# Attention phase: the per-head projection moved earlier in the scalar, tensor and vector engine bodies, with the first projection trip peeled

A Trainium2 kernel in raw Bass, reviewed for correctness before it was run.

## The reference

~~~python
import numpy as np
import jax
import jax.numpy as jnp
def _softmax(x, axis=-1):
    return jax.nn.softmax(x, axis=axis)
def _gelu(x):
    return jax.nn.gelu(x, approximate=True)
def _silu(x):
    return jax.nn.silu(x)
def _sigmoid(x):
    return jax.nn.sigmoid(x)
def _layernorm(x, axis=-1, eps=1e-05):
    m = jnp.mean(x, axis=axis, keepdims=True)
    v = jnp.var(x, axis=axis, keepdims=True)
    return (x - m) / jnp.sqrt(v + eps)
def _scatter_add(tgt, idx, src, axis=0):
    return tgt.at[idx].add(src)
def _segment_sum(src, seg, n):
    return jax.ops.segment_sum(src, seg, n)
kernel_name = 'mk_decoder_postln_d1_seqx_r4_c6f8db'
def setup_inputs(seed: int=0):
    np.random.seed(seed)
    _w = jnp.asarray
    def _rec_inputs():
        import jax
        import jax.numpy as jnp
        _rk = jax.random.key(seed)
        x = 7.22e-05 + 1 * jax.random.normal(jax.random.fold_in(_rk, 1), (1, 2048, 256), jnp.float32)
        _lenS = 2048 - jax.random.randint(jax.random.fold_in(_rk, 7), (1,), 0, max(1, 2048 // 4) + 1, jnp.int32)
        _lenS2 = 1601 - jax.random.randint(jax.random.fold_in(_rk, 8), (1,), 0, max(1, 1601 // 4) + 1, jnp.int32)
        _ctx_1024P = jax.random.normal(jax.random.fold_in(_rk, 11), (1, 16, 256), jnp.float32)
        _ctx_1024c = jax.random.dirichlet(jax.random.fold_in(_rk, 511), 0.3 * jnp.ones((16,), jnp.float32), (1, 1601))
        _ctx_1024t = jnp.einsum('bsk,bkd->bsd', _ctx_1024c, _ctx_1024P)
        _ctx_1024t = _ctx_1024t * jax.lax.rsqrt(jnp.mean(jnp.square(_ctx_1024t)) + 1e-12) * 0.953939
        ctx_1024 = 4.13588e-05 + 0.999923 * (_ctx_1024t + 0.3 * jax.random.normal(jax.random.fold_in(_rk, 611), (1, 1601, 256), jnp.float32))
        return (x, ctx_1024)
    x, ctx_1024 = _rec_inputs()
    def _L0_attn_setup():
        import jax, jax.numpy as jnp
        import numpy as np
        HEADS = 16
        DIM_HEAD = 64
        T_MAX = DIM_HEAD
        def _cope(q, sim, pos_emb):
            G = jax.nn.sigmoid(sim)
            P = jnp.flip(jnp.cumsum(jnp.flip(G, axis=-1), axis=-1), axis=-1)
            P = jnp.minimum(P, T_MAX - 1)
            P_floor = jnp.floor(P)
            P_ceil_i = jnp.ceil(P).astype(jnp.int32)
            P_floor_i = P_floor.astype(jnp.int32)
            E = jnp.einsum('bnc,ct->bnt', q, pos_emb)
            E_ceil = jnp.take_along_axis(E, P_ceil_i, axis=-1)
            E_floor = jnp.take_along_axis(E, P_floor_i, axis=-1)
            w = P - P_floor
            return w * E_ceil + (1.0 - w) * E_floor
        key = jax.random.key(seed)
        ks = jax.random.split(key, 6)
        B, N, D = (1, 512, 256)
        inner = HEADS * DIM_HEAD
        return {'x': jax.random.normal(ks[0], (B, N, D), dtype=jnp.float32), 'Wq': jax.random.normal(ks[1], (D, inner), dtype=jnp.float32) * 0.02, 'Wkv': jax.random.normal(ks[2], (D, 2 * inner), dtype=jnp.float32) * 0.02, 'Wout': jax.random.normal(ks[3], (inner, D), dtype=jnp.float32) * 0.02, 'b_out': jnp.zeros((D,), dtype=jnp.float32), 'pos_emb': jax.random.normal(ks[4], (DIM_HEAD, T_MAX), dtype=jnp.float32) * 0.02}
    _L0_attn_all = _L0_attn_setup()
    _L0_attn_in = {k: v for k, v in _L0_attn_all.items() if k in ('Wq', 'Wkv', 'Wout', 'b_out', 'pos_emb')}
    del _L0_attn_all
    def _L0_xattn_setup():
        import jax, jax.numpy as jnp
        import numpy as np
        DIM = 256
        key = jax.random.key(seed)
        ks = jax.random.split(key, 10)
        B, SQ, SKV, D = (4, 512, 512, DIM)
        s = 1.0 / np.sqrt(D)
        return {'query': jax.random.normal(ks[0], (B, SQ, D), dtype=jnp.float32), 'key_value': jax.random.normal(ks[1], (B, SKV, D), dtype=jnp.float32), 'Wq': jax.random.normal(ks[2], (D, D), dtype=jnp.float32) * s, 'bq': jnp.zeros((D,), dtype=jnp.float32), 'Wk': jax.random.normal(ks[3], (D, D), dtype=jnp.float32) * s, 'bk': jnp.zeros((D,), dtype=jnp.float32), 'Wv': jax.random.normal(ks[4], (D, D), dtype=jnp.float32) * s, 'bv': jnp.zeros((D,), dtype=jnp.float32), 'Wo': jax.random.normal(ks[5], (D, D), dtype=jnp.float32) * s, 'bo': jnp.zeros((D,), dtype=jnp.float32)}
    _L0_xattn_all = _L0_xattn_setup()
    _L0_xattn_in = {k: v for k, v in _L0_xattn_all.items() if k in ('Wq', 'bq', 'Wk', 'bk', 'Wv', 'bv', 'Wo', 'bo')}
    del _L0_xattn_all
    def _L0_ffn_setup():
        import jax, jax.numpy as jnp
        import numpy as np
        D_MODEL, D_FF, RANK = (256, 1024, 64)
        B, S = (4, 1024)
        key = jax.random.key(seed)
        ks = jax.random.split(key, 7)
        return {'x': jax.random.normal(ks[0], (B, S, D_MODEL), dtype=jnp.float32), 'U1': jax.random.normal(ks[1], (D_MODEL, RANK), dtype=jnp.float32) * 0.02, 'V1': jax.random.normal(ks[2], (RANK, D_FF), dtype=jnp.float32) * 0.02, 'b1': jnp.zeros((D_FF,), dtype=jnp.float32), 'U2': jax.random.normal(ks[3], (D_FF, RANK), dtype=jnp.float32) * 0.02, 'V2': jax.random.normal(ks[4], (RANK, D_MODEL), dtype=jnp.float32) * 0.02, 'b2': jnp.zeros((D_MODEL,), dtype=jnp.float32)}
    _L0_ffn_all = _L0_ffn_setup()
    _L0_ffn_in = {k: v for k, v in _L0_ffn_all.items() if k in ('U1', 'V1', 'b1', 'U2', 'V2', 'b2')}
    del _L0_ffn_all
    return {'x': x, 'ctx_1024': ctx_1024, 'L0_attn_Wq': _L0_attn_in['Wq'], 'L0_attn_Wkv': _L0_attn_in['Wkv'], 'L0_attn_Wout': _L0_attn_in['Wout'], 'L0_attn_b_out': _L0_attn_in['b_out'], 'L0_attn_pos_emb': _L0_attn_in['pos_emb'], 'L0_xattn_Wq': _L0_xattn_in['Wq'], 'L0_xattn_bq': _L0_xattn_in['bq'], 'L0_xattn_Wk': _L0_xattn_in['Wk'], 'L0_xattn_bk': _L0_xattn_in['bk'], 'L0_xattn_Wv': _L0_xattn_in['Wv'], 'L0_xattn_bv': _L0_xattn_in['bv'], 'L0_xattn_Wo': _L0_xattn_in['Wo'], 'L0_xattn_bo': _L0_xattn_in['bo'], 'L0_ffn_U1': _L0_ffn_in['U1'], 'L0_ffn_V1': _L0_ffn_in['V1'], 'L0_ffn_b1': _L0_ffn_in['b1'], 'L0_ffn_U2': _L0_ffn_in['U2'], 'L0_ffn_V2': _L0_ffn_in['V2'], 'L0_ffn_b2': _L0_ffn_in['b2']}
def reference(x, ctx_1024, L0_attn_Wq, L0_attn_Wkv, L0_attn_Wout, L0_attn_b_out, L0_attn_pos_emb, L0_xattn_Wq, L0_xattn_bq, L0_xattn_Wk, L0_xattn_bk, L0_xattn_Wv, L0_xattn_bv, L0_xattn_Wo, L0_xattn_bo, L0_ffn_U1, L0_ffn_V1, L0_ffn_b1, L0_ffn_U2, L0_ffn_V2, L0_ffn_b2):
    import jax
    import jax.numpy as jnp
    def _L0_attn_ref(x, Wq, Wkv, Wout, b_out, pos_emb):
        import jax, jax.numpy as jnp
        import numpy as np
        HEADS = 16
        DIM_HEAD = 64
        T_MAX = DIM_HEAD
        def _cope(q, sim, pos_emb):
            G = jax.nn.sigmoid(sim)
            P = jnp.flip(jnp.cumsum(jnp.flip(G, axis=-1), axis=-1), axis=-1)
            P = jnp.minimum(P, T_MAX - 1)
            P_floor = jnp.floor(P)
            P_ceil_i = jnp.ceil(P).astype(jnp.int32)
            P_floor_i = P_floor.astype(jnp.int32)
            E = jnp.einsum('bnc,ct->bnt', q, pos_emb)
            E_ceil = jnp.take_along_axis(E, P_ceil_i, axis=-1)
            E_floor = jnp.take_along_axis(E, P_floor_i, axis=-1)
            w = P - P_floor
            return w * E_ceil + (1.0 - w) * E_floor
        B, N, D = x.shape
        h, d = (HEADS, DIM_HEAD)
        scale = d ** (-0.5)
        q = x @ Wq
        kv = x @ Wkv
        k, v = jnp.split(kv, 2, axis=-1)
        def to_heads(t):
            return t.reshape(B, N, h, d).transpose(0, 2, 1, 3).reshape(B * h, N, d)
        q, k, v = (to_heads(q), to_heads(k), to_heads(v))
        sim = jnp.einsum('bid,bjd->bij', q, k) * scale
        sim = sim + _cope(q, sim, pos_emb)
        attn = jax.nn.softmax(sim, axis=-1)
        out = jnp.einsum('bij,bjd->bid', attn, v)
        out = out.reshape(B, h, N, d).transpose(0, 2, 1, 3).reshape(B, N, h * d)
        return out @ Wout + b_out
    def _L0_xattn_ref(query, key_value, Wq, bq, Wk, bk, Wv, bv, Wo, bo):
        import jax, jax.numpy as jnp
        import numpy as np
        DIM = 256
        Q = jnp.einsum('bsd,de->bse', query, Wq) + bq
        K = jnp.einsum('btd,de->bte', key_value, Wk) + bk
        V = jnp.einsum('btd,de->bte', key_value, Wv) + bv
        scores = jnp.einsum('bse,bte->bst', Q, K)
        attn = jax.nn.softmax(scores, axis=-1)
        ctx = jnp.einsum('bst,bte->bse', attn, V)
        return jnp.einsum('bse,ef->bsf', ctx, Wo) + bo
    def _L0_ffn_ref(x, U1, V1, b1, U2, V2, b2):
        import jax, jax.numpy as jnp
        import numpy as np
        D_MODEL, D_FF, RANK = (256, 1024, 64)
        B, S = (4, 1024)
        P = jnp.einsum('bsd,dr->bsr', x, U1)
        H = jax.nn.gelu(jnp.einsum('bsr,rf->bsf', P, V1) + b1)
        Q = jnp.einsum('bsf,fr->bsr', H, U2)
        return jnp.einsum('bsr,rd->bsd', Q, V2) + b2
    x = _layernorm(x + _L0_attn_ref(x, L0_attn_Wq, L0_attn_Wkv, L0_attn_Wout, L0_attn_b_out, L0_attn_pos_emb), axis=-1)
    x = _layernorm(x + _L0_xattn_ref(x, ctx_1024, L0_xattn_Wq, L0_xattn_bq, L0_xattn_Wk, L0_xattn_bk, L0_xattn_Wv, L0_xattn_bv, L0_xattn_Wo, L0_xattn_bo), axis=-1)
    x = _layernorm(x + _L0_ffn_ref(x, L0_ffn_U1, L0_ffn_V1, L0_ffn_b1, L0_ffn_U2, L0_ffn_V2, L0_ffn_b2), axis=-1)
    return x
_drawn_inputs = setup_inputs
def setup_inputs(seed=0):
    import zlib
    import numpy as np
    out = dict(_drawn_inputs(seed))
    spreads = {'L0_attn_b_out': (0.0, 0.1),
     'L0_xattn_bq': (0.0, 0.1),
     'L0_xattn_bk': (0.0, 2.0),
     'L0_xattn_bv': (0.0, 0.1),
     'L0_xattn_bo': (0.0, 0.1),
     'L0_ffn_b1': (0.0, 0.8),
     'L0_ffn_b2': (0.0, 0.8)}
    factors = {'L0_attn_Wq': 8.0,
     'L0_attn_Wkv': 5.681,
     'L0_attn_Wout': 8.0,
     'L0_attn_pos_emb': 8.0,
     'L0_ffn_U1': 8.0,
     'L0_ffn_V1': 8.0,
     'L0_ffn_U2': 8.0,
     'L0_ffn_V2': 8.0}
    for name, (base, spread) in spreads.items():
        noise = np.random.default_rng([zlib.crc32(name.encode()), seed]).standard_normal(out[name].shape)
        drawn = base * np.exp(spread * noise) if base else spread * noise
        out[name] = jnp.asarray(drawn.astype(out[name].dtype))
    for name, factor in factors.items():
        out[name] = (out[name] * factor).astype(out[name].dtype)
    return out
~~~

## The kernel before

This version passed the check below.

Parts that the change does not touch are left out, as marked.

~~~python
import concourse.bass as bass
from concourse import mybir
from contextlib import ExitStack
F32 = mybir.dt.float32
F32R = mybir.dt.float32r
I16 = mybir.dt.int16
I32 = mybir.dt.int32
ALU = mybir.AluOpType
ACT = mybir.ActivationFunctionType
AX = mybir.AxisListType
N, D = 2048, 256
H, C, T = 16, 64, 64
P = 128
NT = N // P
DC = D // P
BANK = 512
PAIRS = NT // 2
G = H * PAIRS
STEP = N // PAIRS
W = 176
BITS = 8
VW = C + 1
RND2 = 1.5 * 2.0 ** 24
TAIL = N - W
SATURATED = 2.0 * T - 3.0
SLOTS0 = 8 + 2 * PAIRS - 4
SLOTS = 10
LASTP = G - PAIRS
# ... lines 29 to 35 left out
def attention(nc, A):
    x, Wq, Wkv, pos = A["x"], A["L0_attn_Wq"], A["L0_attn_Wkv"], A["L0_attn_pos_emb"]
    ident, attn, satmin, started, waited = A["ident"], A["attn"], A["satmin"], A["ident_ready"], A["waited"]
    with ExitStack() as ctx:
        def sb(name, shape, dt=F32):
            return ctx.enter_context(nc.sbuf_tensor(name, shape, dt))
        def pb(name, shape, dt=F32):
            return ctx.enter_context(nc.psum_tensor(name, shape, dt))
        def sem(name):
            return ctx.enter_context(nc.semaphore(name))
# ... lines 46 to 53 left out
        V = sb("V", [P, 2, NT, VW])
# ... lines 55 to 92 left out
        xv_in = sem("xv_in")
        k_moved = sem("k_moved")
        far_in = sem("far_in")
        now_in = sem("now_in")
# ... lines 97 to 117 left out
        UNIT = 5
        CH = 8 + BITS + (BITS - 1) + 2
        @block.sync
        def _(sp):
# ... lines 122 to 139 left out
            def move_k(s):
                h, b = s // PAIRS, (s + 7) % PAIRS
                at = bass.ds(b * STEP, STEP)
                sp.dma_start(k_hi[0:C, h % 2, at].bitcast(F32), k_hi[C:P, h % 2, at].bitcast(F32)).then_inc(k_moved, 16)
                sp.dma_start(k_lo[0:C, h % 2, at].bitcast(F32), k_lo[C:P, h % 2, at].bitcast(F32)).then_inc(k_moved, 16)
                sp.dma_start(q2[C:P, h % 2, at].bitcast(F32), stage[0:C, :].bitcast(F32)).then_inc(k_moved, 16)
            weights(0)
            sp.wait_ge(slot_out, 8)
            load_xv(0)
            with sp.Fori(0, PAIRS) as s:
                wait_apart(sp, lo_done, s + 1, waited)
                move_k(s)
                wait_apart(sp, slot_full, s * 2 + 10, waited)
                load_xv(s + 1)
            weights(1)
            sp.wait_ge(k_moved, PAIRS * 48)
            load_far(0)
            load_now(0)
            sp.wait_ge(near_full, 1)
            load_far(1)
            def body(g, late=False, proj=True, far=True, now=True):
                base = slots_before(g, late)
                if far:
                    wait_apart(sp, near_full, g + 2, waited)
                    wait_apart(sp, k_moved, G * 48 if late else g * 48 + PAIRS * 48, waited)
                    load_far(g + 2)
                if proj:
                    wait_apart(sp, lo_done, g + (PAIRS + 1), waited)
                    move_k(g + PAIRS)
                    wait_apart(sp, slot_full, base + 6, waited)
                    load_xv(g + 1)
                if now:
                    wait_apart(sp, bank_full, g * 8 + 8, waited)
                    load_now(g + 1)
            with sp.Fori(0, LASTP // PAIRS - 1) as h:
                with sp.Fori(0, PAIRS) as t:
                    body(h * PAIRS + t)
                weights(h + 2)
            with sp.Fori(LASTP - PAIRS, LASTP) as g:
                body(g)
            with sp.Fori(LASTP, G - 2) as g:
                body(g, late=True, proj=False)
            body(G - 2, late=True, proj=False, far=False)
        @block.gpsimd
        def _(pool):
            nc.gpsimd.memset(V[:, :, :, C:VW], 1.0).then_inc(consts, 1)
            pool.wait_ge(consts, 1)
            nc.gpsimd.iota(rampi[:, :, :], [[0, 2], [-2, W]], base=2 * (W - 1),
                           channel_multiplier=0).then_inc(consts, 1)
            def body(c):
                pool.wait_ge(scanned, c * CH + CH)
                nc.gpsimd.tensor_tensor(prod[:, :, 1:W], frac[:, :, 1:W], z[:, 1, :, 1:W],
                                        ALU.mult).then_inc(prod_done, 1)
            with pool.Fori(0, G) as c:
                body(c)
        @block.scalar
        def _(act):
            for s in range(8):
                act.wait_ge(slot_full, s + 1)
                nc.scalar.activation(xT[:, s // 4, (s % 4) * BANK:(s % 4 + 1) * BANK], ring[s % 2][:, :],
                                     ACT.Copy).then_inc(slot_out, 1)
            act.wait_ge(consts, 1)
            act.wait_ge(dve_consts, 3)
            def project(s, base, k):
                h, b = s // PAIRS, (s + 7) % PAIRS
                act.wait_ge(slot_full, base + k + 1)
                at = bass.ds(b * STEP, STEP)
                nc.scalar.activation(q2[0:C, h % 2, at], ring[k % 2][0:C, 0:STEP], ACT.Copy, scale=C ** -0.5)
                nc.scalar.activation(k_hi[C:P, h % 2, at], ring[k % 2][C:P, 0:STEP], ACT.Copy)\
                    .then_inc(hi_done, 1)
                act.wait_ge(slot_full, base + k + 2)
                nc.scalar.activation(V[:, h % 2, bass.ds((s % PAIRS) * 2, 2), 0:C],
                                     ring[(k + 1) % 2][:, 0:2 * C].rearrange("p (t c) -> p t c", c=C),
                                     ACT.Copy).then_inc(slot_out, 2)
            def near_copy(c):
                act.wait_ge(near_full, c + 1)
                nc.scalar.activation(tanh[:, :, :],
                                     near[:, 2 * T:2 * T + 2 * W].rearrange("p (i w) -> p i w", w=W),
                                     ACT.Tanh, scale=0.5).then_inc(near_out, 1)
                nc.scalar.activation(z[:, 0, :, W - T:W],
                                     near[:, 0:2 * T].rearrange("p (i w) -> p i w", w=T),
                                     ACT.Copy).then_inc(near_out, 1)
            with act.Fori(0, PAIRS) as s:
                project(s, 8 + s * 2, 0)
            near_copy(0)
            act.wait_ge(scanned, 2)
            act.wait_ge(corr_done, 1)
            near_copy(1)
            def transposed(u, base, k):
                for s in range(4):
                    act.wait_ge(slot_full, base + k + s + 1)
                    nc.scalar.activation(probsT[:, u, 4 * s:4 * s + 4, :],
                                         ring[(k + s) % 2][:, :].rearrange("p (t q) -> p t q", q=P),
                                         ACT.Copy).then_inc(slot_out, 1)
            def exps(g, u):
                act.wait_ge(bias_ready, g * 2 + u + 1)
                for half in range(2):
                    cols = slice(half * 2 * BANK, (half + 1) * 2 * BANK)
                    nc.scalar.activation(probs[:, u, cols], Sc[:, cols], ACT.Exp,
                                         bias=nbias[:, u:u + 1]).then_inc(exp_done, 1)
            def body(g, late=False, first=False, proj=True, far=True):
                base = slots_before(g, late)
                k = 4
                if not first:
                    transposed(1, base, 0)
                exps(g, 0)
                if proj:
                    project(g + PAIRS, base, k)
                    k += 2
                transposed(0, base, k)
                exps(g, 1)
                if far:
                    act.wait_ge(corr_done, g + 2)
                    near_copy(g + 2)
            body(0, first=True)
            with act.Fori(1, LASTP) as g:
                body(g)
            with act.Fori(LASTP, G - 2) as g:
                body(g, late=True, proj=False)
            body(G - 2, late=True, proj=False, far=False)
            body(G - 1, late=True, proj=False, far=False)
            transposed(1, slots_before(G, True), 0)
        @block.tensor
        def _(pe):
            pe.wait_ge(started, 2)
            pe.wait_ge(x_in, 16)
            for s in range(8):
                if s >= 2:
                    pe.wait_ge(slot_out, s - 1)
                for j in range(4):
                    last = nc.tensor.transpose(ring[s % 2][:, j * P:(j + 1) * P],
                                               xs[:, (s % 4) * 4 + j, (s // 4) * P:(s // 4 + 1) * P],
                                               ident[:, :])
                last.then_inc(slot_full, 1)
            def project(s, base, k, weights_at):
                b = (s + 7) % PAIRS
                pe.wait_ge(w_in, weights_at)
                if k == 0:
                    wait_apart(pe, lo_done, s, waited)
                pe.wait_ge(slot_out, base + k - 1)
                for c in range(DC):
                    last = nc.tensor.matmul(ring[k % 2][:, 0:STEP], wqk[:, c, :],
                                            xT[:, c, bass.ds(b * STEP, STEP)],
                                            start=c == 0, stop=c == DC - 1)
                last.then_inc(slot_full, 1)
                pe.wait_ge(xv_in, s * 16 + 16)
                pe.wait_ge(slot_out, base + k)
                for i in range(2):
                    for c in range(DC):
                        last = nc.tensor.matmul(ring[(k + 1) % 2][:, i * C:(i + 1) * C],
                                                xv[:, c, i * P:(i + 1) * P], wv[:, c, :],
                                                start=c == 0, stop=c == DC - 1)
                last.then_inc(slot_full, 1)
            def window(c):
                h = c // PAIRS
                pe.wait_ge(far_in, c * 16 + 16)
                for i in range(2):
                    q = q_far[:, i * P:(i + 1) * P]
                    nc.tensor.matmul(E_of(i), q, table_hi[:, :], start=True, stop=False)
                    nc.tensor.matmul(E_of(i), q, table_lo[:, :], start=False, stop=True)
                    nc.tensor.matmul(win_of(i), q, k_hi[:, h % 2, TAIL:N], start=True, stop=False)
                    last = nc.tensor.matmul(win_of(i), q, k_lo[:, h % 2, TAIL:N], start=False, stop=True)
                last.then_inc(near_full, 1)
            pe.wait_ge(slot_out, 8)
            with pe.Fori(0, PAIRS) as s:
                project(s, 8 + s * 2, 0, 48)
            pe.wait_ge(tabled, 3)
            pe.wait_ge(k_moved, PAIRS * 48)
            window(0)
            pe.wait_ge(near_out, 2)
            window(1)
            BANKS = [0, 1, 3, 2]
            def logits(g, u, n):
                h, b = g // PAIRS, BANKS[n]
                for part, k in enumerate((k_hi, k_lo)):
                    last = nc.tensor.matmul(Sc[:, b * BANK:(b + 1) * BANK], q_now[:, u * P:(u + 1) * P],
                                            k[:, h % 2, b * BANK:(b + 1) * BANK],
                                            start=part == 0, stop=part == 1)
                last.then_inc(bank_full, 1)
            def transposes(u, base, k, s):
                pe.wait_ge(slot_out, base + k + s - 1)
                for j in range(4):
                    last = nc.tensor.transpose(ring[(k + s) % 2][:, j * P:(j + 1) * P],
                                               probs[:, u, (4 * s + j) * P:(4 * s + j + 1) * P], ident[:, :])
                last.then_inc(slot_full, 1)
            def outputs(g, u, base, k, wait_read=True):
                h = g // PAIRS
                if wait_read:
                    pe.wait_ge(out_read, g * 2 + u)
                for t in range(NT):
                    if t % 4 == 0:
                        pe.wait_ge(slot_out, base + k + t // 4 + 1)
                    last = nc.tensor.matmul(out[:, 0:VW], probsT[:, u, t, :], V[:, h % 2, t, :],
                                            start=t == 0, stop=t == NT - 1)
                last.then_inc(out_full, 1)
            def body(g, late=False, first=False, proj=True, far=True):
                base = slots_before(g, late)
                k = 4
                pe.wait_ge(now_in, g * 16 + 16)
                wait_apart(pe, k_moved, (g // PAIRS) * (PAIRS * 48) + PAIRS * 48, waited)
                for n in range(4):
                    if not first and n in (0, 2):
                        wait_apart(pe, exp_done, g * 4 - 1 + n // 2, waited)
                    logits(g, 0, n)
                    if not first:
                        transposes(1, base, 0, n)
                if not first:
                    outputs(g - 1, 1, base, 0)
                if proj:
                    project(g + PAIRS, base, k, (g // PAIRS) * 48 + 96)
                    k += 2
                for n in range(4):
                    if n in (0, 2):
                        wait_apart(pe, exp_done, g * 4 + 1 + n // 2, waited)
                    logits(g, 1, n)
                    if n == 0:
                        pe.wait_ge(exp_done, g * 4 + 2)
                        if proj:
                            wait_apart(pe, lo_done, g + (PAIRS + 1), waited)
                    transposes(0, base, k, n)
                outputs(g, 0, base, k, wait_read=not first)
                if far:
                    pe.wait_ge(near_out, g * 2 + 4)
                    window(g + 2)
            body(0, first=True)
            with pe.Fori(1, LASTP) as g:
                body(g)
            with pe.Fori(LASTP, G - 2) as g:
                body(g, late=True, proj=False)
            body(G - 2, late=True, proj=False, far=False)
            body(G - 1, late=True, proj=False, far=False)
            base = slots_before(G, True)
            pe.wait_ge(exp_done, 4 * G)
            for s in range(4):
                transposes(1, base, 0, s)
            outputs(G - 1, 1, base, 0)
        @block.vector
        def _(dve):
            nc.vector.memset(ones[:, :], 1.0).then_inc(dve_consts, 1)
            nc.vector.memset(twos[:, :], 2.0).then_inc(dve_consts, 1)
            nc.vector.memset(z[:, :, :, :], 0.0).then_inc(dve_consts, 1)
            dve.wait_ge(dve_consts, 3)
            dve.wait_ge(pos_in, 32)
            nc.vector.tensor_scalar(table[:, :], posx[:, :][:, ::-1], posx[:, T - 1:T], float(C) ** 0.5,
                                    ALU.subtract, ALU.mult).then_inc(tabled, 1)
            dve.wait_ge(tabled, 1)
            nc.vector.tensor_copy(table_hi[:, :], table[:, :]).then_inc(tabled, 1)
            dve.wait_ge(tabled, 2)
            nc.vector.tensor_tensor(table_lo[:, :], table[:, :], table_hi[:, :].bitcast(F32), ALU.subtract)\
                .then_inc(tabled, 1)
            dve.wait_ge(consts, 2)
            nc.vector.tensor_scalar(ramp[:, :, :], rampi[:, :, :], RND2, None, ALU.add).then_inc(ramped, 1)
            nc.vector.memset(satmin[:, :], 1e30).then_inc(ramped, 1)
            def after(c, n):
                wait_apart(dve, scanned, c * CH + n, waited)
            def scan_positions(c):
                dve.wait_ge(near_out, c * 2 + 1)
                for i in range(2):
                    nc.vector.tensor_tensor_scan(twoP[:, i, ::-1], tanh[:, i, ::-1], ones[:, :], -1.0,
                                                 ALU.add, ALU.add).then_inc(scanned, 1)
            def round_positions(c):
                after(c, 2)
                nc.vector.tensor_scalar(rnd[:, :, :], twoP[:, :, :], 2.0 * T - 3.0, RND2,
                                        ALU.min, ALU.add).then_inc(scanned, 1)
                nc.vector.tensor_scalar(cut[:, :, :], twoP[:, :, :], 2.0 * T - 3.0, 1.0,
                                        ALU.min, ALU.add).then_inc(scanned, 1)
                nc.vector.tensor_tensor(satmin[:, :], satmin[:, :], twoP[:, :, 0], ALU.min)\
                    .then_inc(ramped, 1)
            def scan_floors(c):
                after(c, 4)
                for i in range(2):
                    nc.vector.tensor_tensor_scan(flo[:, i, ::-1], twos[:, :], rnd[:, i, ::-1], RND2 - 2.0,
                                                 ALU.add, ALU.min).then_inc(scanned, 1)
            def fractions(c):
                after(c, 6)
                nc.vector.scalar_tensor_tensor(frac[:, :, :], flo[:, :, :], RND2, cut[:, :, :],
                                               ALU.subtract, ALU.subtract).then_inc(scanned, 1)
            def distances(c):
                nc.vector.tensor_tensor(dist[:, :, :], ramp[:, :, :], flo[:, :, :],
                                        ALU.subtract).then_inc(scanned, 1)
            def masks(c):
                after(c, 8)
                for b in reversed(range(BITS)):
                    nc.vector.tensor_scalar(mask[:, b, :, :], dist[:, :, :], 2 << b, None,
                                            ALU.bitwise_and).then_inc(scanned, 1)
            def shift(c, b):
                after(c, 8 + BITS + BITS - 1 - b)
                if b == 7:
                    wait_apart(dve, near_out, c * 2 + 2, waited)
                k = W - (1 << b)
                nc.vector.copy_predicated(z[:, 0, :, 0:k], mask[:, b, :, 0:k],
                                          z[:, 0, :, 1 << b:W]).then_inc(scanned, 1)
            def slopes(c):
                after(c, CH - 2)
                nc.vector.tensor_tensor(z[:, 1, :, 1:W], z[:, 0, :, 0:W - 1], z[:, 0, :, 1:W],
                                        ALU.subtract).then_inc(scanned, 1)
            def last_shift(c):
                after(c, CH - 1)
                for i in range(2):
                    last = nc.vector.copy_predicated(
                        z[:, :, i, 1:W - 1], mask[:, 0, i, 1:W - 1].unsqueeze(1).broadcast_to([P, 2, W - 2]),
                        z[:, :, i, 2:W])
                last.then_inc(scanned, 1)
            def corrections(c):
                dve.wait_ge(prod_done, c + 1)
                nc.vector.scalar_tensor_tensor(corr[:, :, 1:W], prod[:, :, 1:W], -0.5, z[:, 0, :, 1:W],
                                               ALU.mult, ALU.add).then_inc(corr_done, 1)
            def bank_max(g, u, n, b):
                dve.wait_ge(bank_full, g * 8 + (u * 4 + n + 1))
                nc.vector.tensor_reduce(mx[:, u, b:b + 1], Sc[:, b * BANK:(b + 1) * BANK], AX.X,
                                        ALU.max).then_inc(dve_unit, 1)
            def add_window(g, u):
                dve.wait_ge(bank_full, g * 8 + (u * 4 + 3))
                dve.wait_ge(corr_done, g + 1)
                nc.vector.tensor_tensor(Sc[:, TAIL + 1:N], Sc[:, TAIL + 1:N], corr[:, u, 1:W],
                                        ALU.add).then_inc(dve_unit, 1)
            def window_max(g, u):
                dve.wait_ge(dve_unit, (g * 2 + u) * UNIT + 3)
                bank_max(g, u, 2, 3)
            def bias(g, u):
                dve.wait_ge(dve_unit, (g * 2 + u) * UNIT + UNIT)
                nc.vector.tensor_reduce(nbias[:, u:u + 1], mx[:, u, :], AX.X, ALU.max,
                                        negate=True).then_inc(bias_ready, 1)
            def normalise(g, u):
                h, t = g // PAIRS, g % PAIRS
                dve.wait_ge(out_full, g * 2 + u + 1)
                nc.vector.reciprocal(rsum[:, u:u + 1], out[:, C:VW]).then_inc(rsum_done, 1)
                dve.wait_ge(rsum_done, g * 2 + u + 1)
                nc.vector.tensor_scalar(attn[:, t * 2 + u, bass.ds(h * C, C)], out[:, 0:C], rsum[:, u:u + 1],
                                        None, ALU.mult).then_inc(out_read, 1)
            def rests(s, par):
                h, b = s // PAIRS, (s + 7) % PAIRS
                at = bass.ds(b * STEP, STEP)
                wait_apart(dve, hi_done, s + 1, waited)
                wait_apart(dve, k_moved, s * 48, waited)
                nc.vector.scalar_tensor_tensor(stage[0:C, :], ring[par][0:C, 0:STEP], C ** -0.5,
                                               q2[0:C, h % 2, at].bitcast(F32), ALU.mult, ALU.subtract)
                nc.vector.tensor_tensor(k_lo[C:P, h % 2, at], ring[par][C:P, 0:STEP],
                                        k_hi[C:P, h % 2, at].bitcast(F32), ALU.subtract).then_inc(lo_done, 1)
            def body(g, first=False, chain=True, proj=True):
                c = g + 1
                if chain:
                    scan_positions(c)
                bank_max(g, 0, 0, 0)
                if chain:
                    round_positions(c)
                bank_max(g, 0, 1, 1)
                if chain:
                    scan_floors(c)
                add_window(g, 0)
                if chain:
                    fractions(c)
                    distances(c)
                window_max(g, 0)
                bank_max(g, 0, 3, 2)
                bias(g, 0)
                if chain:
                    masks(c)
                    for b in (7, 6, 5):
                        shift(c, b)
                if not first:
                    normalise(g - 1, 1)
                if chain:
                    shift(c, 4)
                if proj:
                    rests(g + PAIRS, 0)
                bank_max(g, 1, 0, 0)
                if chain:
                    shift(c, 3)
                bank_max(g, 1, 1, 1)
                if chain:
                    shift(c, 2)
                add_window(g, 1)
                if chain:
                    shift(c, 1)
                window_max(g, 1)
                if chain:
                    slopes(c)
                bank_max(g, 1, 3, 2)
                if chain:
                    last_shift(c)
                bias(g, 1)
                if chain:
                    corrections(c)
                normalise(g, 0)
            with dve.Fori(0, PAIRS) as s:
                rests(s, 0)
            dve.wait_ge(ramped, 2)
            scan_positions(0)
            round_positions(0)
            scan_floors(0)
            fractions(0)
            distances(0)
            masks(0)
            for b in (7, 6, 5, 4, 3, 2, 1):
                shift(0, b)
            slopes(0)
            last_shift(0)
            corrections(0)
            body(0, first=True)
            with dve.Fori(1, LASTP) as g:
                body(g)
            with dve.Fori(LASTP, G - 1) as g:
                body(g, proj=False)
            body(G - 1, chain=False, proj=False)
            normalise(G - 1, 1)
def general_attention(nc, A):
    x, Wq, Wkv, pos = A["x"], A["L0_attn_Wq"], A["L0_attn_Wkv"], A["L0_attn_pos_emb"]
    ident, attn, satmin, waited = A["ident"], A["attn"], A["satmin"], A["waited"]
    with ExitStack() as ctx:
        def sb(name, shape, dt=F32):
            return ctx.enter_context(nc.sbuf_tensor("all_" + name, shape, dt))
        def pb(name, shape, dt=F32):
            return ctx.enter_context(nc.psum_tensor("all_" + name, shape, dt))
        def sem(name):
            return ctx.enter_context(nc.semaphore("all_" + name))
        satrow = sb("satrow", [P, 1])
        satone = sb("satone", [1, 1])
        flag = sb("flag", [1, 1], I32)
        xT = sb("xT", [P, DC, N])
        xv = sb("xv", [P, DC, 2 * P])
        wq = sb("wq", [P, DC, C])
        wk = sb("wk", [P, DC, C])
        wv = sb("wv", [P, DC, C])
        qT = sb("qT", [C, N])
        kT = sb("kT", [C, N])
        V = sb("V", [P, NT, VW])
        q_now = sb("q_now", [C, P])
        posx = sb("posx", [C, T])
        table = sb("table", [C, T])
        etab = sb("etab", [P, T])
        slope = sb("slope", [P, T])
        probs = sb("probs", [P, N])
        rem = sb("rem", [P, N])
        piece = sb("piece", [P, N])
        enc = sb("enc", [P, N])
        ones = sb("ones", [P, N])
        probsT = sb("probsT", [P, NT, P])
        nbias = sb("nbias", [P, 1])
        rsum = sb("rsum", [P, 1])
        Sc = pb("Sc", [P, 4 * BANK])
        tab = pb("tab", [P, BANK])
        ring = [pb(f"ring{i}", [P, BANK]) for i in range(2)]
        out = pb("out", [P, BANK])
        xs = probsT[:, :, :].rearrange("p t q -> p (t q)")
        sat_done = sem("sat_done")
# ... lines 586 to 606 left out
        X_SLOTS = 8
        PROJ = 2 * (N // BANK) + PAIRS
        HEAD = PROJ + 4 * NT
        STEPS = 6
        PIECES = 2 * (T - 1)
# ... lines 612 to 616 left out
        def _(sp):
            with sp.If(needed(sp) > 0):
# ... lines 619 to 625 left out
                sp.wait_ge(slot_out, X_SLOTS)
                with sp.Fori(0, H) as h:
                    wait_apart(sp, slot_full, h * HEAD + X_SLOTS, waited)
                    for dst, src, lo in ((wq, Wq, 0), (wk, Wkv, 0), (wv, Wkv, H * C)):
# ... lines 630 to 635 left out
        def _(act):
            with act.If(needed(act) > 0):
# ... lines 638 to 641 left out
                for s in range(X_SLOTS):
                    half, c = s // 4, s % 4 // 2
                    at = half * N // 2 + s % 2 * BANK
                    empty(s, s % 2, xT[:, c, at:at + BANK], ring[s % 2][:, :])
                with act.Fori(0, H) as h:
                    base = h * HEAD + X_SLOTS
                    for b in range(N // BANK):
# ... lines 649 to 652 left out
                    for s in range(PAIRS):
                        empty(base + (8 + s), s % 2, V[:, 2 * s:2 * s + 2, 0:C],
                              ring[s % 2][:, 0:2 * C].rearrange("p (t c) -> p t c", c=C))
                    with act.Fori(0, NT) as t:
                        u = h * NT + t
                        act.wait_ge(slot_out, h * HEAD + t * 4 + (X_SLOTS + PROJ))
# ... lines 659 to 669 left out
        def _(pe):
            pe.wait_ge(sat_done, 1)
            nc.tensor.transpose(out[0:1, 0:P], satrow[:, 0:1], ident[:, :]).then_inc(sat_turned, 1)
            with pe.If(needed(pe) > 0):
# ... lines 674 to 683 left out
                pe.wait_ge(consts, 4)
                with pe.Fori(0, H) as h:
                    base = h * HEAD + X_SLOTS
                    wait_apart(pe, w_in, h * 48 + 48, waited)
# ... lines 688 to 695 left out
                    for s in range(PAIRS):
# ... lines 697 to 703 left out
                        last.then_inc(slot_full, 1)
                    with pe.Fori(0, NT) as t:
                        u = h * NT + t
                        wait_apart(pe, q_ready, u + 1, waited)
# ... lines 708 to 730 left out
        def _(dve):
# ... lines 732 to 736 left out
            with dve.If(needed(dve) > 0):
# ... lines 738 to 743 left out
                def after(u, n):
                    wait_apart(dve, stepped, u * STEPS + n, waited)
                with dve.Fori(0, H) as h:
                    with dve.Fori(0, NT) as t:
                        u = h * NT + t
                        wait_apart(dve, tanh_done, u + 1, waited)
# ... lines 750 to 762 left out
                        after(u, 5)
                        with dve.Fori(0, T - 1) as p:
                            at = u * PIECES + p * 2
                            nc.vector.tensor_scalar(piece[:, :], rem[:, :], 0.0, 2.0, ALU.max, ALU.min)\
# ... lines 767 to 781 left out
def cross_and_ffn(nc, A, out):
    with ExitStack() as ctx:
        def sb(name, shape, dt=F32):
            return ctx.enter_context(nc.sbuf_tensor(name, shape, dt))
        def pb(name, shape, dt=F32):
            return ctx.enter_context(nc.psum_tensor(name, shape, dt))
        def sem(name):
            return ctx.enter_context(nc.semaphore(name))
        ident, attn, started, waited = A["ident"], A["attn"], A["ident_ready"], A["waited"]
        M = A["ctx_1024"].shape[1]
        MT = (M + P - 1) // P
        MR = M - (MT - 1) * P
        MB = [(b * BANK, min(BANK, M - b * BANK)) for b in range((M + BANK - 1) // BANK)]
        KI = H * C // P
        R, FF = A["L0_ffn_U1"].shape[1], A["L0_ffn_V1"].shape[1]
        FC = FF // P
        EPS = 1e-5
# ... lines 799 to 827 left out
        QT = sb("QT", [P, DC, P])
# ... lines 829 to 878 left out
        ORDER = [("cnT", "Z"), ("atT0", "X"), ("atT1", "X"), ("x2T", "Z"), ("prT0", "Y"), ("prT1", "Y"),
                 ("pT", "Z"), ("prT2", "Y"), ("prT3", "Y"), ("h0", "Z"), ("h1", "Z"), ("x1T", "X"),
                 ("qT", "Z"), ("QT", "X")]
        MISC = [("Wo", "Z"), ("Wout", "X"), ("V2", "Z")]
        NORM = [("x2", "Z"), ("x1", "X"), ("x3", "Z")]
        def numbered(order, stages):
            return {name: k for k, name in enumerate(n for n, s in order if s in stages)}
        def stages_of(t):
            if isinstance(t, int):
                return "X" if t < 0 else "XY" if t == 0 else "YZ" if t == NT - 1 else "XYZ"
            return "XYZ"
        VSLOTS = [(0, 1), (1, 1)] + [(2 * k, 2) for k in range(1, MT // 2)] + [(MT - 1, 1)]
        CTX_SLOTS = 4 * len(MB) + len(VSLOTS)
        def at_iteration(order, t, before):
            n = {s: len([1 for _, q in order if q == s]) for s in "XYZ"}
            if isinstance(t, int) and t <= 0:
                return before + (n["X"] if t == 0 else 0)
            return before + 2 * n["X"] + n["Y"] + (n["X"] + n["Y"] + n["Z"]) * (t - 1)
# ... lines 897 to 901 left out
        def _(sp):
# ... lines 903 to 933 left out
            reload(0)
            with sp.Fori(1, NT - 2) as t:
                reload(t)
                store(t - 1)
# ... lines 938 to 942 left out
        def _(pool):
# ... lines 944 to 957 left out
            def input_residual(t):
                pool.wait_ge(xin_in, t * 16 + 16)
                if not (isinstance(t, int) and t == 0):
                    pool.wait_ge(misc_read, at_iteration(MISC, t - 2, 0)
                                 + numbered(MISC, stages_of(t - 2))["Wout"] + 1)
# ... lines 963 to 979 left out
            body(0, Z=False)
            with pool.Fori(1, NT - 1) as t:
                body(t)
            body(NT - 1, X=False)
# ... lines 984 to 989 left out
        def _(act):
# ... lines 991 to 1049 left out
            body(0, "XY")
            with act.Fori(1, NT - 1) as t:
                body(t, "XYZ")
            body(NT - 1, "YZ")
            body(NT, "Z")
        @block.tensor
        def _(pe):
# ... lines 1057 to 1091 left out
            def body(t, stages):
# ... lines 1093 to 1099 left out
                def into_misc(name):
                    if isinstance(mbase, int) and mbase + m[name] == 0:
                        return
                    pe.wait_ge(misc_read, mbase + m[name])
# ... lines 1104 to 1110 left out
                def scores(b):
# ... lines 1112 to 1115 left out
                    last.then_inc(s_full, 1)
                def four_transposes(name, src, first, count=4, last_rows=P):
                    r = slot(name)
                    for j in range(count):
                        lo = (first + j) * P
                        w = last_rows if j == count - 1 else P
                        last = nc.tensor.transpose(r[0:w, j * P:(j + 1) * P], src[:, lo:lo + w], ident[:, :])
                    done(last)
                X, Y, Z = (q in stages for q in "XYZ")
# ... lines 1125 to 1127 left out
                if Y:
                    if not (isinstance(t, int) and t == 0):
                        pe.wait_ge(exp_done, t)
                    pe.wait_ge(slot_out, base)
# ... lines 1132 to 1181 left out
                if Y:
                    filled("prT3")
                    if not (isinstance(t, int) and t == 0):
                        pe.wait_ge(cn_done, t)
                    for k in range(MT):
# ... lines 1187 to 1214 left out
            body(0, "XY")
            with pe.Fori(1, NT - 1) as t:
                body(t, "XYZ")
            body(NT - 1, "YZ")
            body(NT, "Z")
        @block.vector
        def _(dve):
# ... lines 1222 to 1232 left out
            def body(t, stages):
                X, Y, Z = (q in stages for q in "XYZ")
# ... lines 1235 to 1252 left out
                if X:
                    dve.wait_ge(xb_done, t + 2)
                    norm(base + s["x1"], base + s["x1"], 0, y1, xb[:, :], x1, x1_done)
                    if not (isinstance(t, int) and t < 0):
                        dve.wait_ge(x1b_done, t + 1)
                    scaled(base + s["x1"], 0, y1, x1, x1_done)
# ... lines 1259 to 1264 left out
                if Z:
                    dve.wait_ge(x2b_done, t)
                    norm(base + s["x3"], base + s["x3"], 2, y3, x2b[:, :], res, res_done)
                    if not (isinstance(t, int) and t == 1):
                        dve.wait_ge(stored, (t - 1) * 16)
                    scaled(base + s["x3"], 2, y3, res, res_done)
# ... lines 1271 to 1276 left out
            body(1, "XYZ")
            with dve.Fori(2, NT - 1) as t:
                body(t, "XYZ")
            body(NT - 1, "YZ")
            body(NT, "Z")
def layer(nc, A, out):
    ctx = ExitStack()
    with ctx:
        def sb(name, shape, dt=F32):
            return ctx.enter_context(nc.sbuf_tensor(name, shape, dt))
# ... lines 1287 to 1289 left out
        A["waited"] = ctx.enter_context(nc.semaphore("waited"))
        A["ident_ready"] = ident_ready = ctx.enter_context(nc.semaphore("ident_ready"))
# ... lines 1292 to 1301 left out
_INS = ["x", "ctx_1024", "L0_attn_Wq", "L0_attn_Wkv", "L0_attn_Wout", "L0_attn_b_out", "L0_attn_pos_emb",
        "L0_xattn_Wq", "L0_xattn_bq", "L0_xattn_Wk", "L0_xattn_bk", "L0_xattn_Wv", "L0_xattn_bv", "L0_xattn_Wo",
        "L0_xattn_bo", "L0_ffn_U1", "L0_ffn_V1", "L0_ffn_b1", "L0_ffn_U2", "L0_ffn_V2", "L0_ffn_b2"]
def kernel(**inputs):
# ... lines 1306 to 1311 left out
    for name in _INS:
        a = _np.ascontiguousarray(inputs[name])
        arrays[f"in_{name}_dram"] = a
        args[name] = nc.dram_tensor(f"in_{name}_dram", a.shape, _mybir.dt.from_np(a.dtype), kind="ExternalInput").ap()
    out = nc.dram_tensor("out_0_dram", (1, N, D), _mybir.dt.float32, kind="ExternalOutput").ap()
# ... lines 1317 to 1320 left out
~~~

## The change

Each pipeline step `g` also projects one block of Q, K and V for the next head. The change issues that projection sooner: before `exps(g, 0)` on the scalar engine, before `outputs(g - 1, 1)` on the tensor engine, and before the mask work on the vector engine. The low-part residuals and the moves of K then start earlier and overlap the position chain. The first trip of the projection loop is peeled on the tensor and vector engines, so that waits for a count of zero disappear.

~~~diff
--- before.py
+++ after.py
@@ -241,12 +241,12 @@
                 base = slots_before(g, late)
                 k = 4
                 if not first:
                     transposed(1, base, 0)
-                exps(g, 0)
                 if proj:
                     project(g + PAIRS, base, k)
                     k += 2
+                exps(g, 0)
                 transposed(0, base, k)
                 exps(g, 1)
                 if far:
                     act.wait_ge(corr_done, g + 2)
@@ -273,9 +273,9 @@
                 last.then_inc(slot_full, 1)
             def project(s, base, k, weights_at):
                 b = (s + 7) % PAIRS
                 pe.wait_ge(w_in, weights_at)
-                if k == 0:
+                if k == 0 and not isinstance(s, int):
                     wait_apart(pe, lo_done, s, waited)
                 pe.wait_ge(slot_out, base + k - 1)
                 for c in range(DC):
                     last = nc.tensor.matmul(ring[k % 2][:, 0:STEP], wqk[:, c, :],
@@ -300,9 +300,10 @@
                     nc.tensor.matmul(win_of(i), q, k_hi[:, h % 2, TAIL:N], start=True, stop=False)
                     last = nc.tensor.matmul(win_of(i), q, k_lo[:, h % 2, TAIL:N], start=False, stop=True)
                 last.then_inc(near_full, 1)
             pe.wait_ge(slot_out, 8)
-            with pe.Fori(0, PAIRS) as s:
+            project(0, 8, 0, 48)
+            with pe.Fori(1, PAIRS) as s:
                 project(s, 8 + s * 2, 0, 48)
             pe.wait_ge(tabled, 3)
             pe.wait_ge(k_moved, PAIRS * 48)
             window(0)
@@ -342,13 +343,13 @@
                         wait_apart(pe, exp_done, g * 4 - 1 + n // 2, waited)
                     logits(g, 0, n)
                     if not first:
                         transposes(1, base, 0, n)
-                if not first:
-                    outputs(g - 1, 1, base, 0)
                 if proj:
                     project(g + PAIRS, base, k, (g // PAIRS) * 48 + 96)
                     k += 2
+                if not first:
+                    outputs(g - 1, 1, base, 0)
                 for n in range(4):
                     if n in (0, 2):
                         wait_apart(pe, exp_done, g * 4 + 1 + n // 2, waited)
                     logits(g, 1, n)
@@ -470,9 +471,10 @@
             def rests(s, par):
                 h, b = s // PAIRS, (s + 7) % PAIRS
                 at = bass.ds(b * STEP, STEP)
                 wait_apart(dve, hi_done, s + 1, waited)
-                wait_apart(dve, k_moved, s * 48, waited)
+                if not isinstance(s, int) or s > 0:
+                    wait_apart(dve, k_moved, s * 48, waited)
                 nc.vector.scalar_tensor_tensor(stage[0:C, :], ring[par][0:C, 0:STEP], C ** -0.5,
                                                q2[0:C, h % 2, at].bitcast(F32), ALU.mult, ALU.subtract)
                 nc.vector.tensor_tensor(k_lo[C:P, h % 2, at], ring[par][C:P, 0:STEP],
                                         k_hi[C:P, h % 2, at].bitcast(F32), ALU.subtract).then_inc(lo_done, 1)
@@ -492,18 +494,18 @@
                     distances(c)
                 window_max(g, 0)
                 bank_max(g, 0, 3, 2)
                 bias(g, 0)
+                if proj:
+                    rests(g + PAIRS, 0)
                 if chain:
                     masks(c)
                     for b in (7, 6, 5):
                         shift(c, b)
                 if not first:
                     normalise(g - 1, 1)
                 if chain:
                     shift(c, 4)
-                if proj:
-                    rests(g + PAIRS, 0)
                 bank_max(g, 1, 0, 0)
                 if chain:
                     shift(c, 3)
                 bank_max(g, 1, 1, 1)
@@ -521,9 +523,10 @@
                 bias(g, 1)
                 if chain:
                     corrections(c)
                 normalise(g, 0)
-            with dve.Fori(0, PAIRS) as s:
+            rests(0, 0)
+            with dve.Fori(1, PAIRS) as s:
                 rests(s, 0)
             dve.wait_ge(ramped, 2)
             scan_positions(0)
             round_positions(0)
~~~

## The check

The check is the build for the chip, then a run in the instruction-level simulator with its race detector on. The run must end, and the outputs must be finite and agree with the reference within bounds. The ways it can end:

A. it passes
B. a data race: two accesses to the same memory (SBUF, PSUM or DRAM) that nothing orders, a PSUM bank conflict among them
C. a semaphore race: a wait that different increments can meet, or an increment or clear that is not ordered with a wait and can change what the wait sees
D. deadlock or hang: instructions wait on each other for ever, whether the build finds the cycle, the simulator stops, or the run times out
E. NaN or inf turns up in an output or on the way
F. wrong values: finite, but they differ from the reference by more than the check allows
G. a read of memory that was never written or still holds another tile's data, or an access out of bounds
H. the build refuses the kernel: no space, an operand or instruction that the hardware rules do not allow, or a check of the builder such as low-precision accumulation
I. the chip stops the program with an error

## The review, before the run

**Ring slots.** In a steady step, transposes use slots `base`..`base+3`, project uses `base+4` and `base+5`, and the second transposes use `base+6`..`base+9`. All three engines still agree on this order.
- The PE project waits `slot_out >= base + 3` and then `base + 4`, which covers the previous users of `ring[0]` and `ring[1]`.
- The vector engine reads `ring[0]` in `rests` after `hi_done`. PE rewrites that bank only after `wait_apart(pe, lo_done, g + (PAIRS + 1), waited)`. No bank conflict here.

**Deadlock.**
- `rests(g + PAIRS, 0)` now sits before `masks`. It needs `hi_done` from the ACT project, which needs the PE project.
- The PE project needs `logits(g, 0, ·)`, the first transposes, the weights and `xv`. None of these waits for anything later in the vector body.
- `k_moved >= s * 48` comes from SP's body `g - 1`, which needs `lo_done` from the previous step and `near_full >= g + 1` from PE body `g - 2`.
- `outputs(g - 1, 1)` waits for `out_read` from the end of the previous vector body. No cycle found.

**Peeling.** `project(0, 8, 0, 48)` and `rests(0, 0)` drop only waits for zero. Trips 1..7 keep theirs, and `rests(8, 0)` in `body(0)` keeps its `k_moved` wait because `s > 0`. Counts are unchanged.

**q2, k_hi, k_lo, stage.** `q2`, `k_hi` and `k_lo` have two head buffers.
- At `g = 8`, ACT writes block 7 of buffer 0. The last readers are `logits(7, 1, ·)`, `window(7)` and `load_now(7)`.
- All of them precede the PE project in PE order or in what PE waited for, and ACT waits on `slot_full` from that project. Safe.
- `stage` is guarded by `k_moved`.

**probsT and out.** `probsT[:, 1]` is rewritten only after the next step's transposes, which follow `outputs(g - 1, 1)`. `out` is guarded by `out_read`. Safe.

**V, the least trusted place.** V has two head buffers, `V = sb("V", [P, 2, NT, VW])`.
- The writer is ACT: `V[:, h % 2, bass.ds((s % PAIRS) * 2, 2), 0:C]` with `s = g + PAIRS`, so its head is `g // PAIRS + 1`.
- The reader is PE: `V[:, h % 2, t, :]` in `outputs(g - 1, 1, base, 0)`, with head `(g - 1) // PAIRS`.
- For most `g` these heads differ by one and use different buffers. When `g` is a multiple of 8 they differ by two and share a buffer.

At `g = 8`, `outputs(7, 1)` belongs to head 0 and reads `V[:, 0, 0..15, :]`. `project(16)` belongs to head 2 and writes `V[:, 0, 0:2, 0:64]`. The same bytes are involved.

The old order protected this. PE ran `outputs(g - 1, 1)` first and then `project`, and ACT wrote V only after `act.wait_ge(slot_full, base + k + 2)`. That increment therefore implied the reads were finished.

Now PE's project comes first. With `base` = 20 + 80 = 100, project raises `slot_full` to 106 and ACT may write V at once. PE meanwhile enters `outputs(7, 1)`, which waits only for `out_read >= 15` and `slot_out >= 101` and up.

Nothing makes ACT wait for `out_full` of that step, and nothing makes PE read before the write. ACT's move ahead of `exps(g, 0)` adds no order, and the old placement would not have supplied it either, since `bias(g, 0)` precedes `normalise(g - 1, 1)`.

The pair is unordered at `g` = 8, 16, …, 112, which is 14 times. PE reads tiles 0 and 1 first, so the values may often come out right. The race detector does not depend on that luck.

**Shapes, dtypes, numerics.** No operand, layout or arithmetic changes; the peeled calls use plain integers where loop values stood. No new uninitialised read.

Chances: A 5%, B 87%, C 2%, D 3%, E 0.5%, F 1.5%, G 0.5%, H 0.5%, I 0%.

Forecast: B

## The result

The version failed with a data race.

~~~text
RaceCondition: Single-core race (core 0)
WRITE(V) without proper synchronization with prior op READ(V) which is PE instruction #847, but this WRITE is only synchronized with PE instructions through #846.
Prior Instruction I-1128 :  PE Matmult out=[dt.float32@out_set:[[512, 128], [1, 65]]] in=[dt.float32@V_set:R[PE_tmp_1126][[2080, 128], [1, 65]], dt.float32@probsT_set+2048:[[4096, 128], [1, 128]]] start_tensor_calc=True stop_tensor_calc=False tile_size=(128, 128) tile_position=(0, 0) 
Current Instruction I-613 : ACT Activation out=[dt.float32@V_set:R[Activation_tmp_611][[2080, 128], [65, 2], [1, 64]]] in=[dt.float32@ring1_set:[[512, 128], [1, 128]], 0, 1, 0] func=ActivationFunctionType.Copy  update:S[slot_out]+=2
~~~

## The repair

A later version passed the same check. Against the failing version:

~~~diff
--- before.py
+++ after.py
@@ -201,32 +201,35 @@
             act.wait_ge(consts, 1)
             act.wait_ge(dve_consts, 3)
             def project(s, base, k):
                 h, b = s // PAIRS, (s + 7) % PAIRS
                 act.wait_ge(slot_full, base + k + 1)
                 at = bass.ds(b * STEP, STEP)
                 nc.scalar.activation(q2[0:C, h % 2, at], ring[k % 2][0:C, 0:STEP], ACT.Copy, scale=C ** -0.5)
                 nc.scalar.activation(k_hi[C:P, h % 2, at], ring[k % 2][C:P, 0:STEP], ACT.Copy)\
                     .then_inc(hi_done, 1)
+            def values(s, base, k):
+                h = s // PAIRS
                 act.wait_ge(slot_full, base + k + 2)
                 nc.scalar.activation(V[:, h % 2, bass.ds((s % PAIRS) * 2, 2), 0:C],
                                      ring[(k + 1) % 2][:, 0:2 * C].rearrange("p (t c) -> p t c", c=C),
                                      ACT.Copy).then_inc(slot_out, 2)
             def near_copy(c):
                 act.wait_ge(near_full, c + 1)
                 nc.scalar.activation(tanh[:, :, :],
                                      near[:, 2 * T:2 * T + 2 * W].rearrange("p (i w) -> p i w", w=W),
                                      ACT.Tanh, scale=0.5).then_inc(near_out, 1)
                 nc.scalar.activation(z[:, 0, :, W - T:W],
                                      near[:, 0:2 * T].rearrange("p (i w) -> p i w", w=T),
                                      ACT.Copy).then_inc(near_out, 1)
             with act.Fori(0, PAIRS) as s:
                 project(s, 8 + s * 2, 0)
+                values(s, 8 + s * 2, 0)
             near_copy(0)
             act.wait_ge(scanned, 2)
             act.wait_ge(corr_done, 1)
             near_copy(1)
             def transposed(u, base, k):
                 for s in range(4):
                     act.wait_ge(slot_full, base + k + s + 1)
                     nc.scalar.activation(probsT[:, u, 4 * s:4 * s + 4, :],
                                          ring[(k + s) % 2][:, :].rearrange("p (t q) -> p t q", q=P),
@@ -238,20 +241,24 @@
                     nc.scalar.activation(probs[:, u, cols], Sc[:, cols], ACT.Exp,
                                          bias=nbias[:, u:u + 1]).then_inc(exp_done, 1)
             def body(g, late=False, first=False, proj=True, far=True):
                 base = slots_before(g, late)
                 k = 4
                 if not first:
                     transposed(1, base, 0)
                 if proj:
                     project(g + PAIRS, base, k)
+                exps(g, 0)
+                if proj:
+                    if not first:
+                        act.wait_ge(out_full, g * 2)
+                    values(g + PAIRS, base, k)
                     k += 2
-                exps(g, 0)
                 transposed(0, base, k)
                 exps(g, 1)
                 if far:
                     act.wait_ge(corr_done, g + 2)
                     near_copy(g + 2)
             body(0, first=True)
             with act.Fori(1, LASTP) as g:
                 body(g)
             with act.Fori(LASTP, G - 2) as g:
~~~

## Which parts matter

Each of these was run through the same check:

- only the part of the repair at lines 210 to 210 (from `act.wait_ge(slot_full, base + k + 2)`) of the failing version: deadlocked ("DeadlockException: Deadlock detected! / simulate(): machine quiescent with 6 timeline(s) still parked — deadlock: /   core 0 I-1981: parked on SemWait { wait: SyncWait { sync_type: semaphore, id: 115, ant_name: Some("hi_done"), wait_mode: sem_ge_reg, wait_value: None, wait_reg: Some("DVE_tmp_1978") }, receive_overhead_ns: 11 }")
- the repair without its part at lines 224 to 224 (from `near_copy(0)`) of the failing version: deadlocked ("DeadlockException: Deadlock detected! / simulate(): machine quiescent with 6 timeline(s) still parked — deadlock: /   core 0 I-2002: parked on SemWait { wait: SyncWait { sync_type: semaphore, id: 115, ant_name: Some("hi_done"), wait_mode: sem_ge_reg, wait_value: None, wait_reg: Some("DVE_tmp_1999") }, receive_overhead_ns: 11 }")
- the repair without its part at lines 247 to 248 (from `k += 2`) of the failing version: deadlocked ("DeadlockException: Deadlock detected! / simulate(): machine quiescent with 33 timeline(s) still parked — deadlock: /   core 0 I-2143: parked on SemWait { wait: SyncWait { sync_type: semaphore, id: 119, ant_name: Some("bank_full"), wait_mode: sem_ge_imm, wait_value: Some(6), wait_reg: None }, receive_overhead_ns: 7 }")

## Why

**The fault.** The change puts the tensor engine's `project(g + PAIRS, base, k, (g // PAIRS) * 48 + 96)` ahead of `outputs(g - 1, 1, base, 0)`. The scalar engine's last wait before its write of `V` is `act.wait_ge(slot_full, base + k + 2)`, and its earlier waits prove no more about the tensor engine. The project's second increment meets that wait.

In the old order that increment came after all reads of `outputs(g - 1, 1)` in tensor order. The Trainium skill's TensorE page says that matmuls complete in program order, so the increment also proved the reads done. In the new order it says nothing about them.

**Where it bites.** The writer's head is `g // PAIRS + 1` and the reader's is `(g - 1) // PAIRS`. `V` has two head buffers, so the two meet when `g` is a multiple of 8. At `g = 8`, `project(16)` writes tiles 0 and 1 of buffer 0. `outputs(7, 1)` reads all sixteen tiles of that buffer.

**The message.** Counting tensor instructions other than waits:
- Before the bodies: 32 transposes, 48 projection matmuls and 16 window matmuls make 96.
- `body(0)` adds 62, which gives 158. Seven bodies of 94 give 816.
- At `g = 8`, `logits(8, 0, ·)` adds 8 and the transposes add 16, which gives 840. The project adds 6, which gives 846.

So #846 is the project's last matmul, as far as the write is synchronized. #847 is the first matmul of `outputs(7, 1)`. The printed operand agrees: `start_tensor_calc=True` means `t == 0`, and `probsT_set+2048` is `u = 1`.

**What cures it.** The line is `act.wait_ge(out_full, g * 2)` before `values(g + PAIRS, base, k)`. `outputs(g - 1, 1)` raises `out_full` to exactly `2 * g`, so the reads are complete before the write. This is a real order, not a silenced check. By reading, the waits in that outputs call are `out_read >= 2 * g - 1`, from the previous vector body, and `slot_out` from the earlier `transposed(1, base, 0)`. The tensor work before it in the step waits for no scalar work that follows the new wait either, so the new wait closes no cycle.

Splitting out `values` and placing `exps(g, 0)` before the wait lets the exponentials run without waiting for `out_full`. By reading, neither is needed for the order.

**What the runs of parts show.** They show that the split must be whole; none isolates the `out_full` wait.
- With only the header of `values`, or without its call in the first loop, the `V` copy and its `.then_inc(slot_out, 2)` are missing there. The tensor engine passes the peeled `project(0, 8, 0, 48)`. At `s = 1` it waits for `slot_out >= 9` while the count is 8. The scalar engine's trip 1 then waits for `slot_full >= 11`, and the vector engine's trip 1 waits for `hi_done >= 2`; the tool prints a parked wait on `hi_done`, without its value.
- Without lines 247 to 248, `values` is never called in the bodies. In `body(0)`, taking `SLOTS0 = 20` as the base, the tensor engine issues `logits(0, 1, 0)`, which brings `bank_full` to 5. It then waits in `transposes` for `slot_out >= 25` while the count is 24. The vector engine's `bank_max(0, 1, 1, 1)` waits for 6, the printed value.

**What could stay.** The repaired version keeps the peeled first trips, the earlier `rests` and, with the new wait beside it, the new tensor order, and it passes.

**Not settled.** Two smaller repairs were not run: the `out_full` wait alone, placed before the `V` copy for trips with `g >= 1`, and `outputs(g - 1, 1)` put back before the tensor project. No run shows whether the simulated values would have differed.

## On a chip

Yes, it could give silently wrong numbers: the overview page of the Trainium skill says that engines run in parallel and synchronize only through semaphores. If the tensor engine is still held at `pe.wait_ge(out_read, g * 2 + u)` when the scalar engine sees the project's increment, tiles 0 and 1 of the old head's V can be overwritten before `outputs(7, 1)` reads them. How often the timing would allow this is not shown by any run.

## The review in hindsight

The review forecast the data race, and both the buffer and the trip were right. The deciding step was to compare head indices across the two engines rather than trust the two-buffer layout: "When `g` is a multiple of 8 they differ by two and share a buffer." It then asked what the wait on `slot_full` had proved in the old order: "That increment therefore implied the reads were finished."

It also refused to credit the scalar engine's reordering with any protection. `bias(g, 0)` stands before `normalise(g - 1, 1)` in vector order, so `exps(g, 0)` never implied that the reads were over.

One detail could have been sharper. The review lists `slot_out >= 101` and up as waits inside `outputs(7, 1)`. The project had already waited for `base + k`, which is 104, so those waits are met on arrival. Of the waits in that call, only `out_read >= 15` can hold the reader back. This does not alter the verdict.

## What to carry to other kernels

When work moves within one engine's program, list every wait on another engine that its later increments satisfy, and ask which earlier reads those increments used to vouch for. A semaphore that signals new data ready may also have been the only proof that an old buffer was free. For double buffers, compute the writer's and the reader's index at each change of head, not just on a middle trip. If the proof is lost, a wait on the reader's own completion count is one candidate, as the repair does with `out_full`; check that its value covers the last read and that the new wait closes no cycle.
